# A change to a kernel

A Trainium2 kernel in raw Bass. Each change is traced through the code before it is run; then its result is given, and at the end why.

## The inputs

The reference program's inputs, by name, type and shape:

~~~text
x: float32 [2, 1024, 256]
ctx_1024: float32 [2, 64, 256]
L0_attn_W_in: float32 [256, 64]
L0_attn_b_in: float32 [64]
L0_attn_W_gate: float32 [256, 256]
L0_attn_b_gate: float32 [256]
L0_attn_W_out: float32 [256, 256]
L0_attn_b_out: float32 [256]
L0_attn_A: float32 [64, 64]
L0_attn_Bm: float32 [64, 64]
L0_attn_C: float32 [256, 64]
L0_attn_D: float32 [256, 64]
L0_xattn_Wq: float32 [256, 256]
L0_xattn_bq: float32 [256]
L0_xattn_Wk: float32 [256, 256]
L0_xattn_bk: float32 [256]
L0_xattn_Wv: float32 [256, 256]
L0_xattn_bv: float32 [256]
L0_xattn_Wo: float32 [256, 256]
L0_xattn_bo: float32 [256]
L0_ffn_Wr: float32 [256, 8]
L0_ffn_br: float32 [8]
L0_ffn_W_up: float32 [4, 256, 682]
L0_ffn_b_up: float32 [4, 682]
L0_ffn_W_down: float32 [8, 682, 256]
L0_ffn_b_down: float32 [8, 256]
~~~

## The kernel

This version passes the check below. Parts that the changes do not touch are left out, as marked.

~~~python
from contextlib import ExitStack
import concourse.bass as bass
from concourse import mybir
def decoder_block(
    nc, x, ctx, w_in, b_in, w_gate, b_gate, w_out, b_out, a_mat, b_mat, c_mat, d_mat,
    wq, bq, wk, bk, wv, bv, wo, bo, wr, br, w_up, b_up, w_down, b_down, out,
):
    F32, F32R, BF16 = mybir.dt.float32, mybir.dt.float32r, mybir.dt.bfloat16
    I32, U32 = mybir.dt.int32, mybir.dt.uint32
    ALU, ACT, AX = mybir.AluOpType, mybir.ActivationFunctionType, mybir.AxisListType
    B, T, D = x.shape
    P = 128
    KC = D // P
    TOK = B * T
    L = 16
    CH = T // L
    NT = TOK // P
    NB = 4
    BLK = TOK // NB
    TPB = BLK // P
    NS = w_in.shape[1]
    SE = ctx.shape[1]
    DK = 16
    HD = D // DK
    PR = HD // 2
# ... lines 26 to 31 left out
    FW = [min(P, F - f * P) for f in range(FC)]
# ... lines 33 to 36 left out
    KQ = 3 * 32
    LAG = {"z1": -5, "mx": 2, "nmt": 6, "sc": 7, "pv": 11, "att": 12, "z2": 13, "x2t": 15, "lg": 16}
    UNITS = range(LAG["z1"], NT + LAG["lg"])
    LEVELS = [1 << k for k in range(6)]
    es = ExitStack()
    with es:
# ... lines 43 to 47 left out
        def place(name, shape, dt, at=None):
            size = 2 if dt is BF16 else 4
            for s in shape[1:]:
                size *= s
            size = -(-size // 32) * 32
            if at is None:
                at = top[0]
                top[0] += size
            assert at + size <= 229344, (name, at + size)
            t = nc.alloc_sbuf_tensor_at(name, shape, dt, offset=at)
            offset_of[name] = at
            end_of[name] = at + size
            return t
        offset_of, end_of = {}, {}
        ident = place("ident", [P, P], F32)
# ... lines 63 to 79 left out
        half_mask = place("half_mask", [P, 2], F32)
# ... lines 81 to 85 left out
        reset_e = place("reset_e", [P, E * B, NT // B], BF16)
        tok_i = place("tok_i", [P, NT], I32)
        junk_m = place("junk_m", [P, 1], F32)
        tok_f = place("tok_f", [P, NT], F32)
        b_in_c = place("b_in_c", [P, 1], F32)
        b_gate_c = place("b_gate_c", [P, KC], F32)
# ... lines 92 to 97 stand in the diff
        wr_s = place("wr_s", [P, KC, E], F32)
        bn6 = place("bn6", [P, 3 * NT, 6], F32)
        mean_var = place("mean_var", [P, 3 * NT, 2], F32)
# ... lines 101 to 109 left out
        XH = place("XH", [P, NB, KC, BLK], F32R)
        XL = place("XL", [P, NB, KC, BLK], F32R)
# ... lines 112 to 115 left out
        HU = place("HU", [P, TOK], F32)
        NMT = place("NMT", [P, 2, BLK], F32R, offset_of["HU"])
        X2T = place("X2T", [P, 2, D], F32, end_of["NMT"])
        HUH = place("HUH", [P, TOK], F32R)
        HUL = place("HUL", [P, TOK], F32R)
# ... lines 121 to 133 left out
        KS = place("KS", [P, PR, B, P], F32R)
# ... lines 135 to 141 left out
        TW = place("TW", [NS, 9, NS], F32)
# ... lines 143 to 161 left out
        ab_s = staged("ab_s", [P, NS])
        mx_s = staged("mx_s", [P, P])
# ... lines 164 to 167 left out
        kt_s = staged("kt_s", [P, KC, B * SE])
        ksf_s = staged("ksf_s", [P, PR, B, 2, SE])
# ... lines 170 to 220 left out
        bank = [es.enter_context(nc.psum_tensor(f"bank{k}", [P, 512], F32)) for k in range(8)]
        def sem(name):
            return es.enter_context(nc.semaphore(name))
        filled = [sem(f"filled{k}") for k in range(8)]
        moved = [sem(f"moved{k}") for k in range(8)]
# ... lines 226 to 231 left out
        for g in UNITS:
# ... lines 233 to 237 left out
        turn_of, uses = {}, [0] * 8
        def product(name, k):
# ... lines 240 to 249 stand in the diff
        product("cd", 0)
        product("ctx", 1)
        product("w1", 7)
        for i in range(L):
            product(("step", i), 6 + i % 2)
            if i % 2 == 0:
                product(("gate", i // 2), 2 + (i // 2) % 2)
            if i % 2 == 1 and 4 + i // 2 < 9:
                product(("pw", POWERS[4 + i // 2]), 4)
                if POWERS[4 + i // 2] < 256:
                    product(("tw", POWERS[4 + i // 2]), 5)
        KSP = [(0, 1, 2), (3, 4), (5, 6), (7,), (), ()]
        for k in range(6):
            product(("carry", k), 6 + k % 2)
            if k < 2:
                product(("kt", k), k)
                product(("v", k), 4 + k)
            for j in KSP[k]:
# ... lines 268 to 276 stand in the diff
                for c in range(KC):
# ... lines 278 to 283 stand in the diff
                    product(("sc", t // TPB, 2 * (t % TPB) + half), 4 + half)
                if half == 0 and live(g, "lg"):
                    product(("lg", g - LAG["lg"]), 1)
                if live(g, "mx"):
                    product(("mx", g - LAG["mx"], half), 2 + half)
                if half == 0 and block_of(g, "nmt") is not None:
                    product(("nmt", block_of(g, "nmt")), 0)
                if half == 0 and live(g, "pv"):
                    product(("pv", g - LAG["pv"]), 7)
            for c in range(KC):
                if block_of(g - c, "q") is not None:
                    product(("q", block_of(g - c, "q"), c), 2 + c)
# ... lines 296 to 324 left out
        def bank_of(name):
            return bank[turn_of[name][0]]
        def wait_filled(eng, name):
            k, u = turn_of[name]
            eng.wait_ge(filled[k], u + 1)
        def wait_moved(eng, name):
            k, u = turn_of[name]
            eng.wait_ge(moved[k], u + 1)
# ... lines 333 to 338 left out
        def sem_filled(name):
            return filled[turn_of[name][0]]
        def sem_moved(name):
            return moved[turn_of[name][0]]
        x_in = [sem(f"x_in{n}") for n in range(NB)]
        ab_in, cd_in, win_in, wg_in, wout_in, wq_in, wo_in = [
            sem(n) for n in ("ab_in", "cd_in", "win_in", "wg_in", "wout_in", "wq_in", "wo_in")]
        b_in_in = sem("b_in_in")
        kv_in, bias1_in, bias2_in = sem("kv_in"), sem("bias1_in"), sem("bias2_in")
        ident_made, pool_consts = sem("ident_made"), sem("pool_consts")
        head_masks, masks_made = sem("head_masks"), sem("masks_made")
        win_zero, mx_made, starts_zero = sem("win_zero"), sem("mx_made"), sem("starts_zero")
        w_hi, w_lo = sem("w_hi"), sem("w_lo")
        xh_made, u_made, xb_added = sem("xh_made"), sem("u_made"), sem("xb_added")
        tw1_made = sem("tw1_made")
        h_start = sem("h_start")
        hu_hi, hu_lo = sem("hu_hi"), sem("hu_lo")
        km_made = sem("km_made")
        wk3_made, ks_hi, ks_made, vb_made, vb_init = [
            sem(n) for n in ("wk3_made", "ks_hi", "ks_made", "vb_made", "vb_init")]
# ... lines 359 to 390 left out
        block = es.enter_context(nc.Block())
        def by_tiles(ap):
# ... lines 393 to 400 stand in the diff
                for i in range(2):
# ... lines 402 to 407 stand in the diff
            sp.dma_start(wg_s[:], w_gate.rearrange("(c p) n -> p c n", p=P)).then_inc(wg_in, 16)
            with nc.allow_non_contiguous_dma(reason="short bias columns"):
# ... lines 410 to 416 left out
                sp.dma_start(bk_c[:], bk.rearrange("(c p) -> p c", p=P)).then_inc(kv_in, 16)
                for k in range(3):
                    sp.dma_start(bk3_c[32 * k:32 * k + 32, :], bk.rearrange("(j p) -> p j", p=32))\
# ... lines 420 to 436 left out
            for n in range(NB):
# ... lines 438 to 440 left out
                if n >= 2:
                    wait_filled(sp, ("sc", n - 2, PR - 1))
# ... lines 443 to 504 left out
        def _(pool):
            link = chain(pool, pool_step)
            link(pool.memset(ident[:], 0.0))
            pool.affine_select(out=ident[:], in_=ident[:], compare_op=ALU.not_equal, fill=1.0,
                               base=0, pattern=[[-1, P]], channel_multiplier=1).then_inc(ident_made, 1)
            pool.memset(win_s[:, :, 0:NS], 0.0).then_inc(win_zero, 1)
            pool.wait_ge(win_zero, 1)
            link(pool.memset(mx_s[NS:P, 0:NS], 0.0))
            pool.wait_ge(ident_made, 1)
            pool.tensor_copy(mx_s[NS:P, NS:P], ident[NS:P, NS:P]).then_inc(mx_made, 1)
# ... lines 515 to 535 left out
            pool.memset(VB[SE:P, :, :, 1, DK:DK + 1], 1.0).then_inc(vb_init, 1)
            pool.wait_ge(vb_init, 2)
            pool.wait_ge(bias1_in, 16 * 3)
            for n in range(NB):
                wait_filled(pool, ("xt", n, KC - 1))
# ... lines 541 to 544 left out
            for base in (0, -2):
                link(pool.affine_select(out=sel_s[:], in_=sel_s[:], compare_op=ALU.not_equal, fill=1.0, base=base,
                                        pattern=[[-4, PR], [-1, 2], [0, SE]], channel_multiplier=1))
            pool.tensor_copy(SEL[:], sel_s[:].rearrange("p j h k -> p j (h k)")).then_inc(ks_made, 1)
            pool.wait_ge(ks_made, 1)
            pool.wait_ge(head_masks, 1)
            for c in range(KC):
                wait_moved(pool, ("kt", c))
                for b in range(B):
                    pool.tensor_tensor(
                        KM[:, b, c], kt_s[:, c, b * SE:(b + 1) * SE].unsqueeze(1).to_broadcast([P, HD // KC, SE]),
                        mask_hi3[:].unsqueeze(2).to_broadcast([P, HD // KC, SE]), ALU.mult).then_inc(km_made, 1)
            pool.wait_ge(ks_hi, 1)
            pool.wait_ge(km_made, 4)
            pool.tensor_tensor(KS[32:64], ksf_s[32:64].rearrange("p j b h k -> p j b (h k)"),
                               KS[32:64].bitcast(F32), ALU.subtract).then_inc(ks_made, 1)
            pool.wait_ge(ks_made, 2)
            for n in range(2, NB):
                for c in range(KC):
                    pool.wait_ge(y_hi, KC * n + c + 1)
                    pool.tensor_tensor(YL[:, n, c], G[:, n, c], YH[:, n, c].bitcast(F32), ALU.subtract)\
                        .then_inc(y_lo_pool, 1)
            scaled = [0]
            def scale(k, width=1, shifted=True):
                at = slice(k, k + width)
                pool.wait_ge(ln_var, k + width)
                link(pool.tensor_scalar(var_eps[:, at].unsqueeze(2), mean_var[:, at, 1:2], EPS, None, ALU.add))
# ... lines 572 to 574 left out
                if shifted:
                    pool.tensor_scalar(shift[:, k:k + 1], mean_var[:, k, 0:1], rstd[:, k:k + 1], -1.0,
                                       ALU.mult, ALU.mult).then_inc(ln_scale, 1)
            for g in UNITS:
                n = block_of(g, "x1t")
                if live(g, "z1"):
                    scale(norm_at[1, g - LAG["z1"]])
                if n is not None:
                    if n == 0:
                        pool.wait_ge(bias2_in, 16 * (4 + NG))
                    wait_filled(pool, ("x1t", n, KC - 1))
                    xs = X[:, TPB * n:TPB * (n + 1), 0:D]
                    pool.tensor_tensor(xs, xs, bo_all[:].unsqueeze(1).to_broadcast([P, TPB, D]), ALU.add)\
                        .then_inc(bo_added, 1)
                if live(g, "z2"):
                    t = g - LAG["z2"]
                    k = norm_at[2, t]
                    scale(k, shifted=False)
                    pool.tensor_scalar(X[:, t, 0:D], X[:, t, 0:D], mean_var[:, k, 0:1], rstd[:, k:k + 1],
                                       ALU.subtract, ALU.mult).then_inc(ln2_out, 1)
# ... lines 595 to 622 left out
            for e in range(E):
# ... lines 624 to 627 left out
                for h in range(2):
                    wait_moved(pool, ("dn", e, h))
                    pool.indirect_dma_start(
                        summed, bass.IndirectOffsetOnAxis(ap=idx[:, 2 * e + h:2 * e + h + 1].bitcast(U32), axis=0),
                        OUT[:, (2 * e + h) % 4, :], None, compute_op=ALU.add).then_inc(scattered[e], 16)
# ... lines 633 to 637 left out
        def _(act):
            link = chain(act, act_step)
            with nc.allow_non_contiguous_dma(reason="short bias columns"):
                act.wait_ge(win_zero, 1)
                act.dma_start(win_s[:, :, NS:P], w_in.rearrange("(c p) n -> p c n", p=P)).then_inc(win_in, 16)
                act.dma_start(b_in_c[NS:P, :], b_in.rearrange("(p a) -> p a", a=1)).then_inc(b_in_in, 16)
            def whole(w, src, arrived):
                act.wait_ge(arrived, 16)
                act.activation(w[0][:], src[:], ACT.Copy).then_inc(w_hi, 1)
            whole(WIN, win_s, win_in)
# ... lines 648 to 654 stand in the diff
                act.activation(HU[NS:P, n * BLK:(n + 1) * BLK], bank_of(("u", n))[NS:P, :], ACT.Identity,
                               bias=b_in_c[NS:P, :]).then_inc(sem_moved(("u", n)), 1)
                m = POWERS[n]
                wait_filled(act, ("tw", m))
                act.activation(TW[:, n + 1, :], bank[5][0:NS, 0:NS], ACT.Copy).then_inc(moved[5], 1)
# ... lines 660 to 665 left out
            act.activation(W1[0][:], bank[7][:, 0:D], ACT.Copy).then_inc(w_hi, 1)
            for i in range(L):
                if i % 2 == 1 and 4 + i // 2 < 9:
                    m = POWERS[4 + i // 2]
                    if m < 256:
                        wait_filled(act, ("tw", m))
                        act.activation(TW[:, 5 + i // 2, :], bank[5][0:NS, 0:NS], ACT.Copy).then_inc(moved[5], 1)
                if i == 0:
                    act.wait_ge(bias1_in, 16 * 3)
                if i % 2 == 1:
                    g = i // 2
                    n, c = g // 2, g % 2
                    wait_filled(act, ("gate", g))
# ... lines 679 to 698 stand in the diff
                r = Y[:, t, :] if which == 3 else X[:, t, 0:D]
                act.activation(r, r, ACT.Identity, bias=shift[:, k:k + 1], scale=rstd[:, k:k + 1])\
                    .then_inc(ln1_out if which == 1 else ln3_out, 1)
            def exps(m, j):
# ... lines 703 to 708 left out
                act.activation(PT[m % 2][:, j, :], bank_of(("sc", m, j))[:], ACT.Exp, scale=SCALE)\
                    .then_inc(sem_moved(("sc", m, j)), 1)
            for g in UNITS:
                n = block_of(g, "x1t")
                if n is not None:
                    r = n % 2
                    for c in range(KC):
# ... lines 716 to 719 left out
                        else:
                            wait_filled(act, ("q", n - 2, KC - 1))
# ... lines 722 to 727 stand in the diff
                        exps(t // TPB, 2 * (t % TPB) + half)
                    if half == 0 and block_of(g, "nmt") is not None:
                        n = block_of(g, "nmt")
                        wait_filled(act, ("nmt", n))
                        if n >= 2:
                            wait_filled(act, ("sc", n - 2, PR - 1))
                        act.activation(NMT[0:32, n % 2, :], bank[0][0:32, :], ACT.Copy).then_inc(moved[0], 1)
                for c in range(KC):
                    n = block_of(g - c, "q")
                    if n is not None:
# ... lines 738 to 742 left out
                        act.activation(QH[:, n % 2, c], bank_of(("q", n, c))[:], ACT.Identity,
                                       bias=bq_c[:, c:c + 1]).then_inc(q_hi, 1)
                if live(g, "att"):
# ... lines 746 to 749 left out
                    act.activation(ATH[:, t % 2], bank_of(("att", t))[:, 0:D], ACT.Copy).then_inc(ath_made, 1)
                if live(g, "x2t"):
# ... lines 752 to 755 left out
                    act.activation(X2T[:, t % 2, :], bank_of(("x2t", t))[:, 0:D], ACT.Copy)\
                        .then_inc(sem_moved(("x2t", t)), 1)
# ... lines 758 to 760 left out
            act.activation(X[:, :, D:RW], S2[:], ACT.Copy).then_inc(routed_made, 1)
            def down_high(e):
# ... lines 763 to 768 left out
                act.activation(BDH[:, e % 3], BDR[:, e % 2], ACT.Copy).then_inc(wd_hi, 1)
            def up_high(g):
# ... lines 771 to 773 left out
                act.activation(WUH[:, g % 2], WUR[:, g % 2], ACT.Copy).then_inc(wu_hi, 1)
# ... lines 775 to 780 left out
            for step in expert_steps:
                g = step[1]
                if step[0] == "gt":
                    for c in range(KC):
# ... lines 785 to 787 left out
                        act.activation(FTH[:, g % 2, c], bank[5 + c][:], ACT.Copy).then_inc(fth_made, 1)
                if step[0] == "up":
# ... lines 790 to 794 left out
                    act.activation(MF[0:FW[f], q % 3], bank[f % 3][0:FW[f], :], ACT.Silu,
                                   bias=b_up_c[0:FW[f], g, f:f + 1]).then_inc(moved[f % 3], 1)
# ... lines 797 to 804 left out
        def _(pe):
            order = [0] * 8
            def turn(name):
                k, u = turn_of[name]
                assert order[k] == u, name
                order[k] += 1
                if u:
                    pe.wait_ge(moved[k], u)
                return bank[k]
# ... lines 814 to 818 left out
                        n += 1
                return last
# ... lines 821 to 830 stand in the diff
                width = m if m <= 8 else 1
                pe.wait_ge(tw1_made, 1)
# ... lines 833 to 836 left out
                own = PW[:, m, :] if m <= 16 else PB[:, l - 5, :]
                pe.matmul(o[0:NS, 0:width * NS], TW[:, l, :], rhs, start=True, stop=True).then_inc(filled[4], 1)
# ... lines 839 to 851 stand in the diff
                o = turn(("u", n))
                wait_moved(pe, ("xt", n, 0))
                wait_moved(pe, ("xt", n, 1))
                split_matmuls(o[:, :], [
                    (both(WIN, ALLP, c, ALLP), (XH[:, n, c], XL[:, n, c])) for c in range(KC)
                ]).then_inc(sem_filled(("u", n)), 1)
                power(POWERS[n])
            pe.wait_ge(cd_in, 32)
            o = turn("cd")
            for c in range(KC):
                last = pe.transpose(o[:, c * P:(c + 1) * P], cd_s[:, c, :], ident[:])
            last.then_inc(filled[0], 1)
# ... lines 864 to 867 left out
            last.then_inc(filled[1], 1)
# ... lines 869 to 871 left out
            pe.matmul(o[:, 0:D], mx_s[:], cdt_s[:], start=True, stop=True).then_inc(filled[7], 1)
# ... lines 873 to 879 left out
            for i in range(L):
# ... lines 881 to 883 left out
                pe.matmul(o[0:NS, 0:B * CH], ab_s[:], hu4[:, :, i, :], start=True, stop=True)\
                    .then_inc(sem_filled(("step", i)), 1)
# ... lines 886 to 896 left out
                if i % 2 == 1:
                    last.then_inc(sem_filled(("gate", g)), 1)
# ... lines 899 to 901 left out
            for k, d in enumerate(LEVELS):
# ... lines 903 to 909 left out
                pe.matmul(o[0:NS, 0:B * (CH - d)], own, HS[:, :, 1:1 + CH - d], start=True, stop=True)\
                    .then_inc(sem_filled(("carry", k)), 1)
                if k < 2:
# ... lines 913 to 917 left out
                    last.then_inc(filled[k], 1)
# ... lines 919 to 922 left out
                    pe.matmul(o[:, 0:D], ones_f[0:1, :], bv_row[:], start=False, stop=True)\
                        .then_inc(filled[4 + k], 1)
                for j in KSP[k]:
                    o = turn(("ks", j))
                    for c in range(KC):
                        last = pe.matmul(o[0:KQ, 0:B * SE], wk3_s[:, c * PR + j].rearrange("p r s -> p (r s)"),
                                         ctd_s[:, c, :, 0, :], start=(c == 0), stop=(c == KC - 1))
                    last.then_inc(sem_filled(("ks", j)), 1)
            wait_moved(pe, ("carry", 5))
            for q in range(4):
                o = turn(("cor", q))
                for i in range(4 * q, 4 * q + 4):
                    if i:
                        last = pe.matmul(o[0:NS, (i % 4) * P:(i % 4 + 1) * P], PW[:, i, :], HS[:, :, 0:CH],
                                         start=True, stop=True)
# ... lines 938 to 950 stand in the diff
                    pe.wait_ge(y_hi, KC * (n + 1))
                    if n < 2:
# ... lines 953 to 955 left out
                o = turn(("z1", t))
                cols = slice(s * P, (s + 1) * P)
                split_matmuls(o[:, 0:D], [
                    ((YH[:, n, c, cols], YL[:, n, c, cols]), both(WOUT, ALLP, c, ALLP)) for c in range(KC)
                ]).then_inc(sem_filled(("z1", t)), 1)
            def transposed(n):
                pe.wait_ge(ln1_out, TPB * (n + 1))
                for c in range(KC):
# ... lines 964 to 966 left out
                    last.then_inc(filled[c], 1)
            def queries(n, c):
# ... lines 969 to 974 left out
                ]).then_inc(sem_filled(("q", n, c)), 1)
            def high_scores(t, c):
# ... lines 977 to 983 left out
                pe.matmul(o[:, :], QH[:, n % 2, c, s * P:(s + 1) * P],
                          KM[:, n // 2, c].rearrange("p h k -> p (h k)"), start=True, stop=True)\
                    .then_inc(sem_filled(("mx", t, c)), 1)
            def maxima_transposed(n):
# ... lines 988 to 992 left out
                last.then_inc(filled[0], 1)
            def scores(m, j):
# ... lines 995 to 1001 left out
                pe.matmul(o[:, :], SEL[:, j, :], NMT[0:32, r, :], start=False, stop=True)\
                    .then_inc(sem_filled(("sc", m, j)), 1)
            def weighted(t, half):
# ... lines 1005 to 1014 left out
                if half == 1:
                    last.then_inc(sem_filled(("pv", t)), 1)
            def attention_transposed(t):
# ... lines 1018 to 1021 left out
                last.then_inc(sem_filled(("att", t)), 1)
            def attention_out(t):
# ... lines 1024 to 1027 left out
                ]).then_inc(sem_filled(("z2", t)), 1)
            def x2_transposed(t):
# ... lines 1030 to 1033 left out
                last.then_inc(sem_filled(("x2t", t)), 1)
            def logits(t):
                if t == 0:
                    pe.wait_ge(bias2_in, 16 * (4 + NG))
                o = turn(("lg", t))
# ... lines 1039 to 1042 left out
                last.then_inc(sem_filled(("lg", t)), 1)
            for g in UNITS:
                if block_of(g, "x1t") is not None:
# ... lines 1046 to 1051 stand in the diff
                        scores(t // TPB, 2 * (t % TPB) + half)
                    if half == 0 and live(g, "lg"):
                        logits(g - LAG["lg"])
# ... lines 1055 to 1071 left out
            pe.transpose(o[:, 0:P], S2[:].rearrange("p t e -> p (t e)"), ident[:]).then_inc(filled[0], 1)
            pe.wait_ge(masks_made, 1)
            for r in range(ROUNDS):
                o = turn(("tot", r))
                pe.wait_ge(cnt_made, r + 1)
                pe.matmul(o[:, 0:3], same_expert[:], cnt[:, r, :], start=True, stop=True)\
                    .then_inc(sem_filled(("tot", r)), 1)
            pe.wait_ge(rt_made, 1)
            o = turn("thr")
            pe.matmul(o[:, 0:E], ones_f[:], rt[:], start=True, stop=True).then_inc(filled[3], 1)
# ... lines 1082 to 1087 left out
            pe.matmul(o[:, 0:P], ident_b[:], flat(cxg), start=False, stop=True).then_inc(filled[4], 1)
# ... lines 1089 to 1095 left out
            pe.matmul(o[:, 0:P], ones_b[:], rows_g, start=False, stop=True).then_inc(filled[5], 1)
# ... lines 1097 to 1101 left out
            last.then_inc(filled[6], 1)
            pe.wait_ge(lh_made, 1)
            o = turn("idx")
            pe.matmul(o[:, 0:16], lh[:].rearrange("p a l -> p (a l)"), mask_16[:], start=True, stop=True)\
                .then_inc(filled[7], 1)
            def tokens(g):
                for c in range(KC):
# ... lines 1109 to 1113 left out
                    last.then_inc(filled[5 + c], 1)
            def up(g, f):
# ... lines 1116 to 1121 left out
                cols = slice(f * P, f * P + FW[f])
                split_matmuls(o[0:FW[f], :], [
                    ((WUH[:, g % 2, c, cols], WUL[:, g % 2, c, cols]), (FTH[:, g % 2, c], FTL[:, g % 2, c]))
                    for c in range(KC)]).then_inc(filled[f % 3], 1)
            def down(e):
# ... lines 1127 to 1130 left out
                for h in range(2):
# ... lines 1132 to 1134 left out
                    cols = slice(first + h * P, first + (h + 1) * P)
                    for f in range(FC):
                        w = FW[f]
                        for a, b in ((MH, WDH), (MH, WDL), (ML, WDH)):
                            last = pe.matmul(o[:, 0:D], a[0:w, g % 2, f, cols], b[0:w, e % 3, f],
                                             start=False, stop=(f == FC - 1 and b is WDH and a is ML))
                    last.then_inc(filled[3 + h], 1)
            for kind, *at in expert_steps:
                {"gt": tokens, "up": up, "dn": down}[kind](*at)
        @block.vector
        def _(dve):
            link = chain(dve, dve_step)
# ... lines 1147 to 1162 stand in the diff
                                bank[4][0:NS, 0:m * NS].rearrange("p (k n) -> p k n", n=NS)).then_inc(moved[4], 1)
            low(WG, wg_s, 2)
            wait_filled(dve, "cd")
            dve.tensor_copy(cdt_s[:], bank[0][:, 0:D]).then_inc(moved[0], 1)
            wait_filled(dve, "ctx")
            for c in range(KC):
                last = dve.tensor_copy(ctd_s[:, c], bank[1][:, c * P:(c + 1) * P].rearrange("p (b s) -> p b s", b=B)
                                       .unsqueeze(2).to_broadcast([P, B, 2, SE]))
            last.then_inc(moved[1], 1)
            def between_steps(i):
                if i == 0:
                    dve.wait_ge(w_hi, 6)
                    dve.tensor_tensor(W1[1][:], bank[7][:, 0:D], W1[0][:].bitcast(F32), ALU.subtract)\
                        .then_inc(moved[7], 1)
# ... lines 1177 to 1182 left out
                if i == 8:
                    dve.wait_ge(kv_in, 128)
                    dve.tensor_copy(wk3_s[:], wk_s[:].rearrange("p c (j s) -> p (c j) s", s=32).unsqueeze(2)
                                    .to_broadcast([P, KC * PR, 3, 32])).then_inc(wk3_made, 1)
                if i == 10:
# ... lines 1188 to 1190 left out
                    link(dve.tensor_copy(col_f[:], col_i[:]))
                    link(dve.tensor_copy(pf[:, 0:2], pbits[:, 0:2]))
                    dve.tensor_scalar(half_mask[:, 0:1], pf[:, 0:1], 0.0, None, ALU.is_equal)
# ... lines 1194 to 1199 stand in the diff
                wait_filled(dve, name)
                got = bank_of(name)[0:NS, 0:B * CH].rearrange("p (b c) -> p b c", b=B)
                dst = hu4[:, :, i + 1, :] if i + 1 < L else HS[:, :, 1:CH + 1]
                dve.tensor_copy(dst, got).then_inc(sem_moved(name), 1)
                if i % 2 == 1 and 4 + i // 2 < 9:
# ... lines 1205 to 1207 left out
                    dve.tensor_copy(dst, bank[4][0:NS, 0:NS]).then_inc(moved[4], 1)
                between_steps(i)
            for k, d in enumerate(LEVELS):
# ... lines 1211 to 1216 left out
                dve.tensor_tensor(HS[:, :, 1 + d:CH + 1], HS[:, :, 1 + d:CH + 1],
                                  bank_of(name)[0:NS, 0:B * (CH - d)].rearrange("p (b c) -> p b c", b=B), ALU.add)\
                    .then_inc(sem_moved(name), 1)
                if k < 2:
                    wait_filled(dve, ("v", k))
                    dve.wait_ge(vb_init, 2)
# ... lines 1223 to 1237 stand in the diff
                i0 = 1 if q == 0 else 0
# ... lines 1239 to 1253 stand in the diff
                    dve.tensor_tensor(G[:, n, c], bank[2 + c][:], G[:, n, c], ALU.mult).then_inc(moved[2 + c], 1)
                if n < 2:
                    for c in range(KC):
# ... lines 1257 to 1262 stand in the diff
                wait_filled(dve, name)
                r = X[:, t, 0:D]
                dve.tensor_tensor(r, bank_of(name)[:, 0:D], r, ALU.add).then_inc(sem_moved(name), 1)
# ... lines 1266 to 1273 left out
            def maxima(t, c):
# ... lines 1275 to 1277 left out
                dve.tensor_reduce(NMF[:, t % 2, c * half:(c + 1) * half],
                                  bank_of(name)[:].rearrange("p (h k) -> p h k", k=SE), AX.X, ALU.max,
                                  negate=True).then_inc(sem_moved(name), 1)
# ... lines 1281 to 1299 left out
            def attended(t):
# ... lines 1301 to 1303 left out
                dve.tensor_tensor(ATT[:, t % TPB, :].rearrange("p (h d) -> p h d", d=DK), weighted_sums(t)[:, :, 0:DK],
                                  REC[:, t % 2, :].unsqueeze(2).to_broadcast([P, HD, DK]), ALU.mult)\
                    .then_inc(sem_moved(("pv", t)), 1)
            def masks():
# ... lines 1308 to 1330 left out
                dve.tensor_scalar(junk_m[:], col_f[:, 0:1], 0.0, None, ALU.mult).then_inc(masks_made, 1)
            for g in UNITS:
                n = block_of(g, "x1t")
                if n is not None:
                    for c in range(KC):
                        dve.wait_ge(x1h_made, KC * n + c + 1)
                        dve.tensor_tensor(X1L[n % 2][:, c], bank[c][:], X1H[n % 2][:, c].bitcast(F32), ALU.subtract)\
                            .then_inc(moved[c], 1)
# ... lines 1339 to 1341 left out
                if live(g, "lg"):
# ... lines 1343 to 1346 left out
                    dve.tensor_tensor(lgt[:, t, :], bank_of(("lg", t))[:, 0:E], br_all[:], ALU.add)\
                        .then_inc(sem_moved(("lg", t)), 1)
# ... lines 1349 to 1353 left out
                    statistics(1, z1, ("z1", z1))
                if live(g, "mx"):
# ... lines 1356 to 1361 stand in the diff
                    inverse_sums(pv)
                if live(g, "mx"):
# ... lines 1364 to 1366 left out
                for c in range(KC):
                    n = block_of(g - c, "q")
                    if n is not None:
                        dve.wait_ge(q_hi, KC * n + c + 1)
                        dve.scalar_tensor_tensor(QL[:, n % 2, c], bank_of(("q", n, c))[:], bq_c[:, c:c + 1],
                                                 QH[:, n % 2, c].bitcast(F32), ALU.add, ALU.subtract)\
                            .then_inc(sem_moved(("q", n, c)), 1)
                if g == 1:
                    masks()
                if live(g, "att"):
                    t = g - LAG["att"]
                    dve.wait_ge(ath_made, t + 1)
                    dve.tensor_tensor(ATL[:, t % 2].rearrange("p c k -> p (c k)"), bank_of(("att", t))[:, 0:D],
                                      ATH[:, t % 2].rearrange("p c k -> p (c k)").bitcast(F32), ALU.subtract)\
                        .then_inc(sem_moved(("att", t)), 1)
# ... lines 1382 to 1395 left out
            dve.tensor_copy(ST[:], bank[0][:, 0:P]).then_inc(moved[0], 1)
# ... lines 1397 to 1399 left out
            for r in range(ROUNDS):
# ... lines 1401 to 1406 left out
                dve.scalar_tensor_tensor(best[:, r, 1:4], bank_of(name)[:, 0:3], TOP - 0.5,
                                         cand[:, r, :].bitcast(F32), ALU.is_ge, ALU.mult)\
                    .then_inc(sem_moved(name), 1)
# ... lines 1410 to 1414 left out
            dve.tensor_scalar(rt[:], ident[:, 0:E], best[:, ROUNDS, 0:1], None, ALU.mult).then_inc(rt_made, 1)
# ... lines 1416 to 1520 left out
~~~

## The check

Each version is built for the chip and then run in the instruction-level simulator with its race detector on. The run must end, and the outputs must be finite and agree with the reference within bounds. A version can fail by a data race, a semaphore race, a deadlock, NaN or inf, wrong values, a read of memory that it has not written, or a refusal by the build. The simulator fills memory that was never written with NaN and refuses most reads of bytes that still belong to an earlier tile. The race detector takes semaphore waits and drains, with what follows from them, as order. Queue order serves between TensorE's matmuls and transposes, except in the row-tile case below; on another engine it does not order a compute instruction's write after an earlier compute instruction's read, whatever the distance. It also counts as data races, when nothing orders them, two engines on one PSUM bank and 32-partition quadrant, reads included; two matmuls from different row tiles of one tiling mode into one bank and quadrant; and two Pool instructions in which different Q7 cores both read or both write the same 16 partitions, the cores being counted from each operand's start partition. A wait on an engine's compute instruction covers its earlier compute instructions. Most reads of SBUF or PSUM bytes last written under another tensor's name are refused, padding included.

## Change 1, to the kernel above

~~~diff
--- before.py
+++ after.py
@@ -92,6 +92,7 @@
         bq_c = place("bq_c", [P, KC], F32)
         bk_c = place("bk_c", [P, KC], F32)
         bk3_c = place("bk3_c", [P, PR], F32)
+        bk3h = place("bk3h", [P, 2, PR], F32)
         bv_row = place("bv_row", [1, D], F32)
         br_all = place("br_all", [P, E], F32)
         b_up_c = place("b_up_c", [P, NG, FC], F32)
@@ -240,10 +241,14 @@
             turn_of[name] = (k, uses[k])
             uses[k] += 1
         POWERS = [1 << k for k in range(9)]
+        def xt_products(n):
+            for c in range(KC):
+                product(("xt", n, c), 6 * (n % 2) + c)
+        xt_products(0)
         product("ab", 6)
         for n in range(NB):
-            for c in range(KC):
-                product(("xt", n, c), c)
+            if n + 1 < NB:
+                xt_products(n + 1)
             product(("u", n), 2 + n % 2)
             product(("pw", POWERS[n]), 4)
             product(("tw", POWERS[n]), 5)
@@ -268,9 +273,12 @@
                 product(("ks", j), 2 + j % 2)
         for q in range(4):
             product(("cor", q), 6 + q % 2)
-        for n in range(NB):
+        Y_UNIT = {2: UNITS[0] + 1, 3: UNITS[0] + 3}
+        def y_products(n):
             for c in range(KC):
                 product(("y", n, c), 2 + c)
+        y_products(0)
+        y_products(1)
         for g in UNITS:
             n = block_of(g, "x1t")
             if n is not None:
@@ -278,6 +286,9 @@
                     product(("x1t", n, c), c)
             if live(g, "z1"):
                 product(("z1", g - LAG["z1"]), 6)
+            for n in (2, 3):
+                if g == Y_UNIT[n]:
+                    y_products(n)
             for half in range(2):
                 if live(g, "sc"):
                     t = g - LAG["sc"]
@@ -393,8 +404,6 @@
             return ap.rearrange("(b c j i) d -> i c b j d", b=B, c=CH, i=2)
         @block.sync
         def _(sp):
-            sp.dma_start(ab_s[0:NS, :], a_mat).then_inc(ab_in, 16)
-            sp.dma_start(ab_s[NS:P, :], b_mat).then_inc(ab_in, 16)
             xr = by_tiles(x.rearrange("b t d -> (b t) d"))
             for n in range(NB):
                 b, j0 = n // 2, (n % 2) * TPB
@@ -402,6 +411,8 @@
                     sp.dma_start(X[CH * i:CH * (i + 1), TPB * n:TPB * (n + 1), 0:D],
                                  xr[i, :, b, j0:j0 + TPB, :]).then_inc(x_in[n], 16)
                 if n == 0:
+                    sp.dma_start(ab_s[0:NS, :], a_mat).then_inc(ab_in, 16)
+                    sp.dma_start(ab_s[NS:P, :], b_mat).then_inc(ab_in, 16)
                     sp.dma_start(PW[:, 1, :], a_mat).then_inc(ab_in, 16)
             sp.dma_start(cd_s[:, :, 0:NS], c_mat.rearrange("(c p) n -> p c n", p=P)).then_inc(cd_in, 16)
             sp.dma_start(cd_s[:, :, NS:P], d_mat.rearrange("(c p) n -> p c n", p=P)).then_inc(cd_in, 16)
@@ -648,7 +659,7 @@
             for n in range(NB):
                 for c in range(KC):
                     wait_filled(act, ("xt", n, c))
-                    act.activation(XH[:, n, c], bank[c][:], ACT.Copy).then_inc(xh_made, 1)
+                    act.activation(XH[:, n, c], bank_of(("xt", n, c))[:], ACT.Copy).then_inc(xh_made, 1)
                 if n == 0:
                     act.wait_ge(b_in_in, 16)
                 wait_filled(act, ("u", n))
@@ -679,20 +690,34 @@
                     act.activation(G[:, n, c], bank_of(("gate", g))[:], ACT.Sigmoid,
                                    bias=b_gate_c[:, c:c + 1]).then_inc(sem_moved(("gate", g)), 1)
             act.wait_ge(kv_in, 128)
-            for c in range(KC):
-                wait_filled(act, ("kt", c))
-                act.activation(kt_s[:, c], bank[c][:, 0:B * SE], ACT.Identity, bias=bk_c[:, c:c + 1])\
-                    .then_inc(moved[c], 1)
+            act.wait_ge(head_masks, 2)
+            for k in range(len(LEVELS)):
+                if k < KC:
+                    wait_filled(act, ("kt", k))
+                    act.activation(kt_s[:, k], bank[k][:, 0:B * SE], ACT.Identity, bias=bk_c[:, k:k + 1])\
+                        .then_inc(moved[k], 1)
+                for j in KSP[k]:
+                    wait_filled(act, ("ks", j))
+                    got = bank_of(("ks", j))[0:KQ, 0:B * SE].rearrange("p (b s) -> p b s", b=B)
+                    for h in range(2):
+                        last = act.activation(ksf_s[0:KQ, j, :, h, :], got, ACT.Identity,
+                                              bias=bk3h[0:KQ, h, j:j + 1], scale=half_mask[0:KQ, h:h + 1])
+                    last.then_inc(sem_moved(("ks", j)), 1)
+            wait_moved(act, ("ks", PR - 1))
+            wait_moved(act, ("ks", PR - 2))
+            act.activation(KS[0:KQ], ksf_s[0:KQ].rearrange("p j b h k -> p j b (h k)"), ACT.Copy).then_inc(ks_hi, 1)
             for n in range(NB):
                 act.wait_ge(h_start, 1)
                 wait_moved(act, ("cor", 1 + 2 * (n % 2)))
                 wait_moved(act, ("cor", 2 * (n % 2)))
                 act.activation(HUH[:, n * BLK:(n + 1) * BLK], HU[:, n * BLK:(n + 1) * BLK], ACT.Copy)\
                     .then_inc(hu_hi, 1)
-            for n in range(NB):
+            def gated_high(n):
                 for c in range(KC):
                     wait_moved(act, ("y", n, c))
                     act.activation(YH[:, n, c], G[:, n, c], ACT.Copy).then_inc(y_hi, 1)
+            gated_high(0)
+            gated_high(1)
             def normalise(which, t):
                 k = norm_at[which, t]
                 act.wait_ge(*((ln_scale, t + 1) if which == 1 else (ln3_shift, t // 4 + 1)))
@@ -722,6 +747,9 @@
                         act.activation(X1H[r][:, c], bank[c][:], ACT.Copy).then_inc(x1h_made, 1)
                 if live(g - 1, "z1"):
                     normalise(1, g - 1 - LAG["z1"])
+                for n in (2, 3):
+                    if g == Y_UNIT[n]:
+                        gated_high(n)
                 for half in range(2):
                     if live(g, "sc"):
                         t = g - LAG["sc"]
@@ -821,10 +849,6 @@
             def both(w, *at):
                 return tuple(x[at] for x in w)
             ALLP = slice(None)
-            pe.wait_ge(ident_made, 1)
-            pe.wait_ge(ab_in, 48)
-            o = turn("ab")
-            pe.transpose(o[0:NS, 0:P], ab_s[:, :], ident[:]).then_inc(filled[6], 1)
             def power(m):
                 l = POWERS.index(m)
                 o = turn(("pw", m))
@@ -839,13 +863,21 @@
                 if m < 256:
                     o = turn(("tw", m))
                     pe.matmul(o[0:NS, 0:NS], own, TW[:, l, :], start=True, stop=True).then_inc(filled[5], 1)
-            for n in range(NB):
+            def x_transposed(n):
                 pe.wait_ge(x_in[n], 32)
                 for c in range(KC):
                     o = turn(("xt", n, c))
                     for s in range(TPB):
                         last = pe.transpose(o[:, s * P:(s + 1) * P], X[:, TPB * n + s, c * P:(c + 1) * P], ident[:])
-                    last.then_inc(filled[c], 1)
+                    last.then_inc(sem_filled(("xt", n, c)), 1)
+            pe.wait_ge(ident_made, 1)
+            x_transposed(0)
+            pe.wait_ge(ab_in, 48)
+            o = turn("ab")
+            pe.transpose(o[0:NS, 0:P], ab_s[:, :], ident[:]).then_inc(filled[6], 1)
+            for n in range(NB):
+                if n + 1 < NB:
+                    x_transposed(n + 1)
                 if n == 0:
                     pe.wait_ge(w_hi, 1)
                     pe.wait_ge(w_lo, 1)
@@ -938,13 +970,15 @@
                 last.then_inc(sem_filled(("cor", q)), 1)
             wait_moved(pe, "w1")
             pe.wait_ge(w_lo, 5)
-            for n in range(NB):
+            def state_output(n):
                 pe.wait_ge(hu_lo, n + 1)
                 for c in range(KC):
                     o = turn(("y", n, c))
                     cols = slice(n * BLK, (n + 1) * BLK)
                     split_matmuls(o[:, :], [(both(W1, ALLP, slice(c * P, (c + 1) * P)), (HUH[:, cols], HUL[:, cols]))])\
                         .then_inc(filled[2 + c], 1)
+            state_output(0)
+            state_output(1)
             def mixer_out(t):
                 n, s = t // TPB, t % TPB
                 if s == 0:
@@ -1046,6 +1080,9 @@
                     transposed(block_of(g, "x1t"))
                 if live(g, "z1"):
                     mixer_out(g - LAG["z1"])
+                for n in (2, 3):
+                    if g == Y_UNIT[n]:
+                        state_output(n)
                 for half in range(2):
                     if live(g, "sc"):
                         t = g - LAG["sc"]
@@ -1147,16 +1184,17 @@
             def low(w, src, n):
                 dve.wait_ge(w_hi, n)
                 dve.tensor_tensor(w[1][:], src[:], w[0][:].bitcast(F32), ALU.subtract).then_inc(w_lo, 1)
-            wait_filled(dve, "ab")
-            dve.tensor_copy(mx_s[0:NS, :], bank[6][0:NS, 0:P]).then_inc(moved[6], 1)
-            wait_moved(dve, "ab")
-            dve.tensor_copy(TW[:, 0, :], mx_s[0:NS, 0:NS]).then_inc(tw1_made, 1)
             low(WIN, win_s, 1)
             for n in range(NB):
                 for c in range(KC):
                     dve.wait_ge(xh_made, KC * n + c + 1)
-                    dve.tensor_tensor(XL[:, n, c], bank[c][:], XH[:, n, c].bitcast(F32), ALU.subtract)\
-                        .then_inc(moved[c], 1)
+                    dve.tensor_tensor(XL[:, n, c], bank_of(("xt", n, c))[:], XH[:, n, c].bitcast(F32), ALU.subtract)\
+                        .then_inc(sem_moved(("xt", n, c)), 1)
+                if n == 0:
+                    wait_filled(dve, "ab")
+                    dve.tensor_copy(mx_s[0:NS, :], bank[6][0:NS, 0:P]).then_inc(moved[6], 1)
+                    wait_moved(dve, "ab")
+                    dve.tensor_copy(TW[:, 0, :], mx_s[0:NS, 0:NS]).then_inc(tw1_made, 1)
                 m = POWERS[n]
                 wait_filled(dve, ("pw", m))
                 dve.tensor_copy(PW[:, m + 1:2 * m + 1, :],
@@ -1194,6 +1232,10 @@
                     dve.tensor_scalar(half_mask[:, 1:2], pf[:, 0:1], 1.0, None, ALU.is_equal)
                     dve.tensor_scalar(mask_hi3[:], col_f[:, 0:8], pf[:, 1:2], None, ALU.is_equal)\
                         .then_inc(head_masks, 1)
+                    dve.wait_ge(head_masks, 1)
+                    for h in range(2):
+                        last = dve.tensor_scalar(bk3h[:, h, :], bk3_c[:], half_mask[:, h:h + 1], None, ALU.mult)
+                    last.then_inc(head_masks, 1)
             hu4 = HU[0:NS, :].rearrange("p (b i c) -> p b i c", b=B, i=L)
             for i in range(L):
                 name = ("step", i)
@@ -1223,15 +1265,13 @@
                     got = bank[4 + k][:, 0:D].rearrange("p (j h d) -> p j h d", j=PR, h=2)
                     dve.tensor_copy(VB[0:SE, k, :, 0, 0:DK], got[0:SE, :, 0, :]).then_inc(vb_made, 1)
                     dve.tensor_copy(VB[SE:P, k, :, 1, 0:DK], got[SE:P, :, 1, :]).then_inc(moved[4 + k], 1)
-                for j in KSP[k]:
-                    wait_filled(dve, ("ks", j))
-                    got = bank_of(("ks", j))[0:KQ, 0:B * SE].rearrange("p (b s) -> p b s", b=B)
-                    for h in range(2):
-                        last = dve.tensor_scalar(ksf_s[0:KQ, j, :, h, :], got, bk3_c[0:KQ, j:j + 1],
-                                                 half_mask[0:KQ, h:h + 1], ALU.add, ALU.mult)
-                    last.then_inc(sem_moved(("ks", j)), 1)
             wait_moved(dve, ("carry", 5))
             dve.tensor_copy(hu4[:, :, 0, :], HS[:, :, 0:CH]).then_inc(h_start, 1)
+            def state_low(n):
+                dve.wait_ge(hu_hi, n + 1)
+                cols = slice(n * BLK, (n + 1) * BLK)
+                dve.tensor_tensor(HUL[:, cols], HU[:, cols], HUH[:, cols].bitcast(F32), ALU.subtract)\
+                    .then_inc(hu_lo, 1)
             for q in range(4):
                 name = ("cor", q)
                 wait_filled(dve, name)
@@ -1239,15 +1279,11 @@
                 to = hu4[:, :, 4 * q + i0:4 * q + 4, :]
                 got = bank_of(name)[0:NS, :].rearrange("p (i b c) -> p b i c", i=4, b=B)[:, :, i0:, :]
                 dve.tensor_tensor(to, to, got, ALU.add).then_inc(sem_moved(name), 1)
-            for n in range(NB):
-                dve.wait_ge(hu_hi, n + 1)
-                cols = slice(n * BLK, (n + 1) * BLK)
-                dve.tensor_tensor(HUL[:, cols], HU[:, cols], HUH[:, cols].bitcast(F32), ALU.subtract)\
-                    .then_inc(hu_lo, 1)
-            wait_moved(dve, ("ks", PR - 1))
-            wait_moved(dve, ("ks", PR - 2))
-            dve.tensor_copy(KS[0:KQ], ksf_s[0:KQ].rearrange("p j b h k -> p j b (h k)")).then_inc(ks_hi, 1)
-            for n in range(NB):
+                if q == 2:
+                    state_low(0)
+            for n in range(1, NB):
+                state_low(n)
+            def gated(n):
                 for c in range(KC):
                     wait_filled(dve, ("y", n, c))
                     wait_moved(dve, ("gate", 2 * n + c))
@@ -1257,6 +1293,8 @@
                         dve.wait_ge(y_hi, KC * n + c + 1)
                         dve.tensor_tensor(YL[:, n, c], G[:, n, c], YH[:, n, c].bitcast(F32), ALU.subtract)\
                             .then_inc(y_lo_dve, 1)
+            gated(0)
+            gated(1)
             def add(which, t, name):
                 if t % TPB == 0:
                     dve.wait_ge(xb_added if which == 1 else bo_added, t // TPB + 1)
@@ -1356,6 +1394,9 @@
                     maxima(mx, 1)
                 if live(g, "z1"):
                     mean_variance(1, z1)
+                for n in (2, 3):
+                    if g == Y_UNIT[n]:
+                        gated(n)
                 if live(g, "mx"):
                     maxima_high(mx)
                 if live(g, "pv"):
~~~

### Trace

**Step 1. The hunks, in order.**
- A new SBUF tensor `bk3h` is placed as [P, 2, PR] F32.
- `xt` products move to banks 6*(n%2)+c, one block ahead. `ab` (bank 6) follows `xt` 0.
- `y` products of blocks 2 and 3 (banks 2, 3) move into units `UNITS[0]+1` and `UNITS[0]+3`.
- SP loads `ab_s` after block 0 of x (`ab_in`).
- ACT reads `xt` by `bank_of`.
- ACT takes the `ks` evacuation and the `KS` copy from DVE (`ksf_s`, `head_masks`, `ks_hi`), and splits `gated_high`.
- PE reorders `x_transposed`, `ab` and `state_output`.
- DVE reorders the `ab` copies, makes `bk3h`, loses the `ks` work, moves `state_low(0)` after `cor` 2, and splits `gated`.
- Pool's printed code is unchanged.

**Step 2. Shapes.** `cd_s` is split 0:NS and NS:P into halves that feed one 128-column transpose, and `VB` splits SE:P, so 64 fits NS and SE. `cd` writes KC*P columns and is read as 0:D, and eight gates over KC=2 give NB=4. `KQ = 3 * 32` is 96 and `LAG["z1"]` is -5, so `UNITS[0]` is -5 and `Y_UNIT` is {2: -4, 3: -2}. `bk3h` takes 4*2*PR bytes per partition, 64 at PR=8. The total cannot be formed and the growth is small.

**Step 3. Do the new `xt` turns match in program order?** Bank 6 goes `ab` (use 0), `xt` 1 (use 1), `xt` 3 (use 2), then the steps. Bank 7 goes `xt` 1, `xt` 3, `w1`. Banks 0 and 1 take `xt` 0, `xt` 2, then `cd` or `ctx`. PE issues `x_transposed(0)`, `ab`, `x_transposed(1)`, u0, power(1), `x_transposed(2)`, u1, and so on, the same order.
- At `x_transposed(1)`, PE waits `moved[6]` >= 1, which is DVE's `mx_s[0:NS, :]` copy. That follows `XL` of block 0, which needs only `xh_made` 1 and 2 from ACT and `w_hi` 1. Neither needs PE beyond `xt` 0.
- At n=2, `x_transposed(3)` waits `moved[6]` >= 2, from `XL` of block 1. That needs ACT's block 1, reached after u0 and `tw` 1, both already issued by PE.
- The last trip, n=3, transposes nothing and needs `moved` of `xt` 3.

The cycle suspected here does not exist, and all `moved[6]` increments there are DVE's.

**Step 4. The load order.** `ab_in` still gets three increments of 16 and PE waits 48. `TW[:, 0, :]` is written after `wait_moved(dve, "ab")`, and `power` waits `tw1_made`.

**Step 5. The new `bk3h` instruction: who writes its source?** DVE runs, at i=10:
`dve.tensor_scalar(bk3h[:, h, :], bk3_c[:], half_mask[:, h:h + 1], None, ALU.mult)`.
Its order is sound. `dve.wait_ge(kv_in, 128)` stands at i=8, and `dve.wait_ge(head_masks, 1)` covers both `half_mask` columns.

The extent is another matter. The source is `bk3_c[:]`, 128 partitions. The printed writer is `for k in range(3): sp.dma_start(bk3_c[32 * k:32 * k + 32, :], ...)`: k=0 gives rows 0:32, k=1 rows 32:64, k=2 rows 64:96. Rows 96:128 get nothing.

The removed reader took `bk3_c[0:KQ, j:j + 1]`, rows 0:96 only, so the earlier version needed no value there. Could an unseen line fill those rows? Some Pool and SP lines are left out, but no printed line does, and `bk3_c` has its own place rather than an alias. The new instruction therefore reads 32 partitions of memory that was never written, which the check names as a failure. The NaN would stay in `bk3h` rows 96:128, since ACT reads `bk3h[0:KQ, ...]`; the read itself is the fault.

**Step 6. The `ks` move to ACT.** ACT computes half_mask*x + bk3*half_mask, equal to the old (x + bk3)*half_mask. The Trainium skill's ScalarE page gives `func(scale * in + bias)` with per-partition pointer operands, so the form is legal. `act.wait_ge(head_masks, 2)` covers both `bk3h` writes. Pool's `head_masks` >= 1 is met by DVE's first increment, and the second is a later DVE instruction. In the k loop PE issues carry, `kt`, `v`, `ks`; ACT frees `kt` and `ks`, DVE frees carry and `v`. ks 2 waits for ks 0 on bank 2, which ACT releases. `ks_hi` follows `wait_moved` on ks 7 and ks 6, so Pool's subtraction is ordered.

**Step 7. Does `state_low(0)` wait on later work?** It waits `hu_hi` >= 1. ACT's n=0 needs `h_start` and `cor` 0 and 1, all earlier on DVE. `cor` 3 then writes i=12..15, outside columns 0:512. No cycle forms here.

**Step 8. Who waits on `y_hi` now that blocks 2 and 3 are late?** Pool, before its `for g in UNITS`, has `for n in range(2, NB)` with `pool.wait_ge(y_hi, KC * n + c + 1)`, that is 5, 6, 7, 8. Before the units ACT runs only `gated_high(0)` and `gated_high(1)`, reaching `y_hi` = 4, so Pool stops at 5.

In ACT's unit -4, `live(g - 1, "z1")` concerns token 0, so `normalise(1, 0)` comes ahead of `gated_high(2)`. It has `act.wait_ge(*((ln_scale, t + 1) ...))`, so `ln_scale` >= 1. The printed increment of `ln_scale` is in Pool's `scale`, whose printed calls are all in Pool's unit loop, behind its wait on `y_hi` 5. ACT waits for Pool, and Pool waits for ACT's fifth `y_hi`. The body of `live` is left out, but its use as `g - LAG["z1"]` makes token 0 live at -5. This is a second fault, a deadlock, and no schedule avoids it because each queue is in program order.

**Step 9. The `y` banks in the units.** Products, PE and DVE place `y` 2 and 3 at the same units, after `z1`. `mx` starts at g=2, so banks 2 and 3 are not taken by it earlier. The placement of `q` depends on left-out lines.

**Step 10. Weighing.** Two faults stand. The read of `bk3_c` rows 96:128 happens at step i=10 of the scan, well before the units, and is certain on the printed writers. The Pool and ACT cycle comes at unit -4, and would be the first failure if a left-out line fills those rows or if the read raises no stop. The forecast is that the run stops first on the read of unwritten `bk3_c` partitions, with deadlock the next likeliest.

Verdict before the run: it reads memory that it has not written, or goes out of bounds (chance of passing: 2 in 100).

### Result

The version read memory that it had not written, or went out of bounds.

~~~text
RuntimeError: Attempt to read data for sbuf tensor bk3_c_81 (id: 38) accessed memory that's partially uninitialized
~~~

## Trying a fix

Step 5 holds: `bk3_c_81` is the tensor read by `bk3_c[:]` in the new `bk3h` line, partly uninitialized in rows 96:128. Bounding both operands to 0:KQ supplies ACT. Step 8's cycle also needs curing: Pool's low parts for blocks 2 and 3 must follow `Y_UNIT`.

~~~diff
--- before.py
+++ after.py
@@ -571,5 +571,5 @@
                                KS[32:64].bitcast(F32), ALU.subtract).then_inc(ks_made, 1)
             pool.wait_ge(ks_made, 2)
-            for n in range(2, NB):
+            def gated_low(n):
                 for c in range(KC):
                     pool.wait_ge(y_hi, KC * n + c + 1)
@@ -591,4 +591,7 @@
                 if live(g, "z1"):
                     scale(norm_at[1, g - LAG["z1"]])
+                for m in (2, 3):
+                    if g == Y_UNIT[m]:
+                        gated_low(m)
                 if n is not None:
                     if n == 0:
@@ -1235,5 +1238,6 @@
                     dve.wait_ge(head_masks, 1)
                     for h in range(2):
-                        last = dve.tensor_scalar(bk3h[:, h, :], bk3_c[:], half_mask[:, h:h + 1], None, ALU.mult)
+                        last = dve.tensor_scalar(bk3h[0:KQ, h, :], bk3_c[0:KQ, :], half_mask[0:KQ, h:h + 1],
+                                                 None, ALU.mult)
                     last.then_inc(head_masks, 1)
             hu4 = HU[0:NS, :].rearrange("p (b i c) -> p b i c", b=B, i=L)
~~~

DVE now reads only the 96 rows that SP fills, all that ACT uses. In units -4 and -2 Pool gives `ln_scale` before waiting on `y_hi`, so ACT can pass `normalise`; `y_lo_pool` still counts four increments in order. Left-out code may reuse the bytes of `G`, `HUH` or staged tensors too early, or take banks 2 and 3 for `q`. A pass is more likely than not. Chance of passing: 69 in 100.

The patched version passed the check.

The run confirms that the two mends together pass the check, though it was not run on a chip; neither mend was tested alone. The operand slices remove the read of rows 96:128, and `gated_low` breaks the cycle read from the code, so the patch cures. It gives up nothing that the change set out to do: Pool's low parts of blocks 2 and 3 move into the units beside `gated_high` and `gated`. The fears about left-out reuse were guesses and did not come true.

## Why change 1 failed

The rule comes from the check: a DVE instruction such as this `tensor_scalar` may read only bytes that something has written, and a wait orders a read after its writers but cannot supply rows that nobody writes. Before the change the reader's slice `bk3_c[0:KQ, j:j + 1]` kept within the written rows. For the second fault, each engine runs its queue in order, so a wait must not stand ahead of the work that leads to its increment.

On a chip this read alone would do no harm, by the code: each lane works on its own partition, the stray values land in `bk3h` rows 96:128, and the reader takes only `bk3h[0:KQ, h, j:j + 1]`. Only the checker objects to it (not run on a chip).

The trace in hindsight. The forecast was right. Step 5 decided it, by setting the operand's extent against the DMAs; its reservation about left-out lines is settled by the message. Step 8's second fault was not reached in the failing run, so it rests on the code, and partly on the left-out body of `live`. The patched version does not have it, since Pool's wait on `y_hi` now follows `scale` within the unit; no run shows the deadlock by itself. What step 8 calls token 0 is tile 0, a tile of 128 tokens, since `NT = TOK // P`; the cycle is the same. Step 9 leaves `q` open because the body of `block_of`, which places it, is left out.

To carry over. When a change derives a new tensor from an old one over all partitions, compare that operand's partition range with what the source's writers fill. An earlier reader may have sliced to the written rows, as `0:KQ` did here. When work moves later on one engine, look also at the engines whose waits on it did not move.
